# A change to a kernel

A Trainium2 kernel in Tile for eight cores. Each change is traced through the code before it is run; then its result is given, and at the end why.

## The inputs

From the reference program:

~~~python
kernel_name = 'mk_macaron_d1_jaxref_r8_437aff'
~~~

The reference program's inputs, by name, type and shape, before any split over the cores:

~~~text
L0_attn_x: bfloat16 [16, 256, 128]
L0_attn_W_in: bfloat16 [128, 512]
L0_attn_conv_w: bfloat16 [4, 1, 256]
L0_attn_conv_b: bfloat16 [256]
L0_attn_W_x: bfloat16 [256, 96]
L0_attn_W_dt: bfloat16 [64, 256]
L0_attn_b_dt: bfloat16 [256]
L0_attn_A_log: bfloat16 [256, 16]
L0_attn_D: bfloat16 [256]
L0_attn_W_out: bfloat16 [256, 128]
L0_ffn_gate_w: bfloat16 [128, 64]
L0_ffn_gate_b: bfloat16 [64]
L0_ffn_w1: bfloat16 [64, 128, 512]
L0_ffn_b1: bfloat16 [64, 512]
L0_ffn_w2: bfloat16 [64, 512, 128]
L0_ffn_b2: bfloat16 [64, 128]
~~~

## The kernel

This version passes the check below. Parts that the changes do not touch are left out, as marked.

~~~python
from concourse import mybir
import concourse.bass as bass
F32 = mybir.dt.float32
BF = mybir.dt.bfloat16
F16 = mybir.dt.float16
I32 = mybir.dt.int32
U32 = mybir.dt.uint32
A = mybir.AluOpType
AF = mybir.ActivationFunctionType
AX = mybir.AxisListType
RG = [list(range(8))]
LNEXP, GELU = "natural_log_exp_and_others", "gelu_and_others"
R8 = ("core_a", "core_b", "hbm")
def input_shard_spec():
    return {
        "L0_attn_x": (R8, None, None),
        "L0_ffn_w1": (R8, None, None),
        "L0_ffn_b1": (R8, None),
        "L0_ffn_w2": (R8, None, None),
        "L0_ffn_b2": (R8, None),
    }
class K:
    def __init__(self, tc, ins, outs):
        self.tc, self.nc, self.ins, self.outs = tc, tc.nc, ins, outs
    def load(self):
        nc, ins, p = self.nc, self.ins, self.p
        T = lambda shape, dt, name: p.tile(shape, dt, name=name)
# ... lines 28 to 44 left out
        nc.scalar.dma_start(out=self.gw[:], in_=ins["L0_ffn_gate_w"][:, :])
        nc.scalar.dma_start(out=rows[:, 0:64], in_=ins["L0_ffn_gate_b"][:].unsqueeze(0))
        q.dma_start(out=self.b1[:], in_=ins["L0_ffn_b1"][:, :])
        q.dma_start(out=rows[:, 64:1088], in_=ins["L0_attn_conv_w"].rearrange("k o c -> o (k c)"))
        q.dma_start(out=rows[:, 1088:1344], in_=ins["L0_attn_conv_b"][:].unsqueeze(0))
        q.dma_start(out=self.w1[:], in_=ins["L0_ffn_w1"].rearrange("e d h -> d e h"))
        for h in range(2):
            self.load_w2(q, h)
        q.dma_start(out=self.b2[:], in_=ins["L0_ffn_b2"][:, :])
        q.dma_start(out=self.win[:], in_=ins["L0_attn_W_in"][:, :])
    def load_w2(self, q, h):
        q.dma_start(out=self.w2[:, 4 * h:4 * h + 4].rearrange("p e k d -> p e (k d)"),
                    in_=self.ins["L0_ffn_w2"].rearrange("e (p k) d -> p e (k d)", k=4)[:, 4 * h:4 * h + 4])
    def load_rest(self, q):
        ins = self.ins
        q.dma_start(out=self.wx[:], in_=ins["L0_attn_W_x"].rearrange("(m p) c -> p m c", p=128))
        q.dma_start(out=self.wdt[:], in_=ins["L0_attn_W_dt"][:, :])
        q.dma_start(out=self.bdt[:], in_=ins["L0_attn_b_dt"][:].unsqueeze(0))
        q.dma_start(out=self.alog[:], in_=ins["L0_attn_A_log"].rearrange("(m p) n -> p m n", p=128))
        q.dma_start(out=self.dvec[:], in_=ins["L0_attn_D"].rearrange("(m p) -> p m", p=128))
        q.dma_start(out=self.wout[:], in_=ins["L0_attn_W_out"].rearrange("(m p) d -> p m d", p=128))
    def consts(self):
        nc, p = self.nc, self.p
        V, G, S = nc.vector, nc.gpsimd, nc.scalar
        T = lambda shape, dt, name: p.tile(shape, dt, name=name)
        io = lambda t, pat, base=0, cm=0: G.iota(t, pat, base=base, channel_multiplier=cm, allow_small_or_imprecise_dtypes=True)
        S.preload_act_table_set(LNEXP)
        vf = self.vf = T([128, 128], F32, "c_vf")
        io(vf[:], [[1, 128]], 0, -1)
# ... lines 74 to 77 left out
        self.idb = T([128, 128], BF, "idb")
# ... lines 79 to 85 left out
        E = V
# ... lines 87 to 110 left out
        io(self.c64[:], [[0, 8], [1, 64]])
        self.iot = T([128, 512], F16, "iot")
        io(self.iot[:], [[1, 512]])
        self.tokoff = T([128, 8, 4], F32, "tokoff")
        io(self.tokoff[:], [[512, 8], [0, 4]])
# ... lines 116 to 119 left out
        self.shf = T([128, 128], BF, "shf")
        G.tensor_scalar(self.shf[:], df[:], 8.0, None, A.is_equal)
        self.dmx = T([128, 128], BF, "dmx")
        G.tensor_tensor(self.dmx[:], self.idb[:], self.shf[:], A.subtract)
        self.c2 = T([128, 512], BF, "c2")
        G.tensor_tensor(self.c2[:].rearrange("p (e c) -> p e c", e=8), self.c64[:].rearrange("p (e c) -> p e c", e=8),
                        em[:].unsqueeze(2).broadcast_to([128, 8, 64]), A.add)
        self.df, self.dfi = df, dfi
        sk = T([32, 32], F32, "c_sk")
        io(sk[:], [[2, 4], [8, 4], [1, 2]], 0, -1)
        self.s32 = T([32, 32], BF, "s32")
        G.tensor_scalar(self.s32[:], sk[:], 0.0, None, A.is_equal)
        for tb in self.tb[0] + self.tb[1]:
            G.memset(tb[:, :, 134:136], 0.0)
        G.memset(self.g[:], 0.0)
    def consts2(self):
        nc, p = self.nc, self.p
        V, G, S = nc.vector, nc.gpsimd, nc.scalar
        T = lambda shape, dt, name: p.tile(shape, dt, name=name)
        V.tensor_single_scalar(self.dfi[:], self.dfi[:], 7, A.bitwise_and)
        same = T([128, 128], F32, "c_same")
        V.tensor_scalar(same[:], self.dfi[:], 0.0, None, A.is_equal)
        self.mex = T([128, 128], BF, "mex")
        V.scalar_tensor_tensor(self.mex[:], self.df[:], 0.0, same[:], A.is_gt, A.mult)
    def consts_sel(self, a):
        p, S = self.p, self.nc.scalar
        T = lambda shape, dt, name: p.tile(shape, dt, name=name)
        if a == 0:
            self.sel8 = T([8, 512], BF, "sel8")
            S.activation(self.sel8[:].rearrange("p (e c) -> p e c", e=8), self.idb[0:8, 0:8].unsqueeze(2).broadcast_to([8, 8, 64]), AF.Copy)
            self.sel32 = T([32, 4, 512], BF, "sel32")
        for j in (2 * a, 2 * a + 1):
            S.activation(self.sel32[:, j, :].rearrange("p (x c) -> p x c", x=8), self.s32[:, 8 * j:8 * j + 8].unsqueeze(2).broadcast_to([32, 8, 64]), AF.Copy)
    def consts3(self):
        nc, p = self.nc, self.p
        V, G, S = nc.vector, nc.gpsimd, nc.scalar
        T = lambda shape, dt, name: p.tile(shape, dt, name=name)
        V.tensor_scalar(self.dz[:], self.dz[:], self.tf[:, 3:4], None, A.add)
        pid = V.partition_id()
        self.eown = T([128, 8], F32, "eown")
        V.tensor_copy(self.eown[:], self.dz[:, bass.ds(pid * 8, 8)])
    def consts_b1(self):
        nc, P, S = self.nc, self.nc.tensor, self.nc.scalar
        ps = self.psb([128, 32])
        for k in range(4):
            P.transpose(ps[:, 8 * k:8 * k + 8], self.b1[:, k::4], self.idb[0:8, 0:8])
        bt = self.w.tile([128, 32], BF, name="b1t")
        S.activation(bt[:], ps[:], AF.Copy)
        ps = self.psb([32, 128])
        P.transpose(ps[:], bt[:], self.idb[:])
        self.b1k = self.p.tile([32, 128], BF, name="b1k")
        S.activation(self.b1k[:], ps[:], AF.Copy)
    def gate_consts(self):
        nc, p = self.nc, self.p
        V = nc.vector
        T = lambda shape, dt, name: p.tile(shape, dt, name=name)
# ... lines 176 to 185 left out
    def consts_mem(self):
        nc, p = self.nc, self.p
        G = nc.gpsimd
        T = lambda shape, dt, name: p.tile(shape, dt, name=name)
        self.idf = T([128, 128], F32, "idf")
        G.tensor_scalar(self.idf[:], self.vf[:], 0.0, None, A.is_equal)
        self.cm = T([128, 128], BF, "cm")
        G.tensor_scalar(self.cm[:], self.idf[:], -1.0 / 128, None, A.add)
    def consts_mem2(self):
        nc, p = self.nc, self.p
        G = nc.gpsimd
        T = lambda shape, dt, name: p.tile(shape, dt, name=name)
        self.dA = [T([128, 4, 256], BF, f"dA{k}") for k in range(4)]
        for t in self.dA:
            G.memset(t[:, :, 0:1], 0.0)
        self.xpad = [T([128, 259], BF, f"xpad{b}") for b in range(2)]
        for t in self.xpad:
            G.memset(t[:, 0:3], 0.0)
    def consts_mem3(self):
        nc, p = self.nc, self.p
        G = nc.gpsimd
        T = lambda shape, dt, name: p.tile(shape, dt, name=name)
        self.uTz = [T([128, 2, 2, 2, 128], BF, f"uTz{b}") for b in range(2)]
        for t in self.uTz:
            G.memset(t[64:128, 0], 0.0)
            G.memset(t[0:64, 1], 0.0)
    def consts_cw(self):
        nc, S = self.nc, self.nc.scalar
        self.cw = []
        for k in range(2):
            ps = self.ps1()
            nc.tensor.matmul(ps[:], self.one1[:, 0:128], self.rows[:, 64 + 512 * k:576 + 512 * k], start=True, stop=True)
            cw = self.w.tile([128, 512], BF, name=f"cw{k}")
            S.activation(cw[:], ps[:], AF.Copy)
            self.cw.append(cw)
    def consts_wk(self):
        nc, p = self.nc, self.p
        G = nc.gpsimd
        T = lambda shape, dt, name: p.tile(shape, dt, name=name)
        self.wk = T([128, 4, 256], BF, "wk")
        for k in range(2):
            G.tensor_tensor(self.wk[:, 2 * k:2 * k + 2, :], self.win[:, 0:256].unsqueeze(1).broadcast_to([128, 2, 256]),
                            self.cw[k][:].rearrange("p (k c) -> p k c", k=2), A.mult)
    def consts_wk2(self):
        nc, p = self.nc, self.p
        G = nc.gpsimd
        T = lambda shape, dt, name: p.tile(shape, dt, name=name)
        self.wxh = T([128, 2, 96], BF, "wxh")
        G.tensor_scalar(self.wxh[:], self.wx[:], 0.5, None, A.mult)
        self.id64 = T([128, 64], BF, "id64")
        G.tensor_tensor(self.id64[:], self.idb[:, 0:64], self.idb[:, 64:128], A.add)
    def consts_wdt(self):
        nc, p = self.nc, self.p
        P, S = nc.tensor, nc.scalar
        self.wxd = p.tile([128, 2, 256], BF, name="wxd")
        ps = self.psb([64, 2, 128])
        for m in range(2):
            P.transpose(ps[:, m, :], self.wx[:, m, 0:64], self.idb[:])
        self.wxt = self.w.tile([64, 2, 128], BF, name="wxt")
        S.activation(self.wxt[:], ps[:], AF.Copy)
    def consts_wdt2(self):
        P, S = self.nc.tensor, self.nc.scalar
        ps = self.ps1()
        for m in range(2):
            P.matmul(ps[:, 256 * m:256 * m + 256], self.wxt[:, m, :], self.wdt[:], start=True, stop=True)
        S.activation(self.wxd[:].rearrange("p m c -> p (m c)"), ps[:], AF.Copy, scale=0.5)
    def consts_out(self):
        nc, p = self.nc, self.p
        G = nc.gpsimd
        T = lambda shape, dt, name: p.tile(shape, dt, name=name)
        dh = T([128, 2], F32, "dh")
        G.tensor_scalar(dh[:], self.dvec[:], 0.5, None, A.mult)
        self.dd = T([128, 2, 128], BF, "dd")
        for m in range(2):
            G.tensor_scalar(self.dd[:, m], self.idb[:], dh[:, m:m + 1], None, A.mult)
        self.woh = T([128, 2, 128], BF, "woh")
        G.tensor_scalar(self.woh[:], self.wout[:], 0.5, None, A.mult)
    def warm(self, n):
        ps = self.psy()
        for _ in range(n):
            self.nc.tensor.matmul(ps[:], self.onesm[:], self.c64[:], start=True, stop=True)
    def const_A(self):
        S, G = self.nc.scalar, self.nc.gpsimd
        self.Am = self.p.tile([128, 2, 16], F32, name="Am")
        S.activation(self.Am[:], self.alog[:], AF.Exp)
        G.tensor_scalar(self.Am[:], self.Am[:], -1.0, None, A.mult)
    def ps1(self):
        return self.pp.tile([128, 512], F32, name="ps1", tag="ps1", bufs=3)
    def psb(self, shape):
        return self.pp.tile(shape, BF, name="psb", tag="ps1", bufs=3)
    def psy(self):
        return self.pp.tile([128, 512], F32, name="psy", tag="psy", bufs=1)
    def ps2(self):
        return self.pp.tile([128, 1024], F32, name="ps2", tag="ps2", bufs=2)
    def route(self, L, b, xrow, lgmm, cc, then=None):
        nc, w = self.nc, self.w
        V, S, G, P = nc.vector, nc.scalar, nc.gpsimd, nc.tensor
        N = f"{L}{b}"
        bn = w.tile([128, 2, 6], F32, name=f"bn{N}")
        mv = w.tile([128, 2, 2], F32, name=f"mv{N}")
        for i in range(2):
            V.bn_stats(bn[:, i, :], xrow(i))
        for i in range(2):
            V.bn_aggr(mv[:, i, :], bn[:, i, :])
        yield
        rstd = w.tile([128, 2], F32, name=f"rstd{N}")
        S.activation(rstd[:], mv[:, :, 1], AF.Ln, bias=self.eps[:])
        S.activation(rstd[:], rstd[:], AF.Exp, scale=-0.5)
        if then:
            then()
        tb = self.tb[L][b]
        xn = lambda E: [E.tensor_scalar(tb[:, i, 0:128], self.rowsb(L, b, i), mv[:, i, 0:1], rstd[:, i:i + 1], A.subtract, A.mult)
                        for i in range(2)]
        if L == 0:
            xn(G)
        lg = self.ps1()
        for i in range(2):
            lgmm(i, lg[:, 64 * i:64 * i + 64])
        yield
        lo = w.tile([128, 2, 64], F32, name=f"lo{N}")
        m8 = w.tile([128, 2, 8], F32, name=f"m8{N}")
        for i in range(2):
            V.scalar_tensor_tensor(lo[:, i, :], lg[:, 64 * i:64 * i + 64], rstd[:, i:i + 1], self.gb[:], A.mult, A.add)
        for i in range(2):
            V.max(m8[:, i, :], lo[:, i, :])
        mask = w.tile([128, 2, 64], BF, name=f"mask{N}")
        V.tensor_tensor(mask[:], lo[:], m8[:, :, 2:3].broadcast_to([128, 2, 64]), A.is_ge)
        e3 = w.tile([128, 2, 3], F32, name=f"e3{N}")
        V.tensor_tensor(e3[:], m8[:, :, 0:3], m8[:, :, 0:1].broadcast_to([128, 2, 3]), A.subtract)
        ix = w.tile([128, 2, 8], U32, name=f"ix{N}")
        for i in range(2):
            V.max_index(ix[:, i, :], m8[:, i, :], lo[:, i, :])
        cnt = self.cnt[L][b]
        ps = self.ps1()
        P.matmul(ps[0:64, 0:128], mask[:, 0], self.ule[:], start=True, stop=False)
        P.matmul(ps[0:64, 0:128], mask[:, 1], self.ult[:], start=False, stop=True)
        P.matmul(ps[0:64, 128:256], mask[:, 0], self.ule[:], start=True, stop=False)
        P.matmul(ps[0:64, 128:256], mask[:, 1], self.ule[:], start=False, stop=True)
        yield
        S.activation(e3[:], e3[:], AF.Exp)
        S.activation(cnt[:], ps[0:64, 0:256], AF.Copy)
        self.inc[b] = cc.remote_dma_broadcast_einops(self.md[64 * b:64 * b + 64, :], cnt[:], remote_sem=cc.sems[0],
                                                     rearrange="R (S e) t -> S (R e) t", sizes=dict(S=8))
        if L == 1:
            xn(V)
        V.tensor_copy(tb[:, :, 131:134], ix[:, :, 0:3])
        sm = w.tile([128, 2], F32, name=f"sm{N}")
        yield
        V.reduce_sum(sm[:], e3[:], AX.X)
        V.reciprocal(sm[:], sm[:])
        V.scalar_tensor_tensor(tb[:, :, 128:131], e3[:], 0.5, sm[:].unsqueeze(2).broadcast_to([128, 2, 3]), A.mult, A.mult)
        yield
        self.inc[2 + b] = cc.remote_dma_broadcast_einops(
            self.tbl[:].rearrange("(r b p i) f -> b p r (i f)", r=8, b=2, i=2)[b],
            tb[:].rearrange("p i f -> p (i f)"), remote_sem=cc.sems[1], repeat="R p f -> S p R f")
    def experts(self, L, cc, fill=None):
        fill = fill or {}
        run = lambda k: fill[k]() if k in fill else None
        nc, w, tc = self.nc, self.w, self.tc
        V, S, G, P = nc.vector, nc.scalar, nc.gpsimd, nc.tensor
        md, g, tbl, mdx = self.md, self.g, self.tbl, self.mdx
        self.warm(3)
        run("sel0")
        cc.wait_inc(cc.sems[0], self.inc[0] + self.inc[1], acquire=[md[:]])
        px = self.ps1()
        P.matmul(px[:, 0:1], self.mex[:], md[:, 255:256], start=True, stop=True)
        oh = w.tile([128, 512], BF, name="oh")
        pxs = w.tile([128, 1], F32, name="pxs")
        V.tensor_copy(pxs[:], px[:, 0:1])
        V.tensor_scalar(oh[:], self.c2[:], pxs[:], None, A.is_ge)
        run("eown")
        pd = self.ps1()
        P.matmul(pd[:, 0:256], self.dmx[:], md[:], start=True, stop=True)
        P.matmul(pd[:, 256:257], self.shf[:], md[:, 255:256], start=True, stop=True)
        S.activation(mdx[:, 0:257], pd[:, 0:257], AF.Copy)
        run("sel1")
        self.warm(2)
        cl = w.tile([128, 4], F32, name="cl")
        ct = w.tile([128, 4], F32, name="ct")
        tok = w.tile([128, 4], F32, name="tok")
        toki = w.tile([128, 4], U32, name="toki")
        jk = w.tile([128, 256], BF, name="jk")
        jk2 = w.tile([128, 256], BF, name="jk2")
# ... lines 369 to 375 left out
        for q in range(2):
            V.tensor_scalar(cl[:, 2 * q:2 * q + 2], scs[q][:, :, 256], -1.0, self.ccol[:], A.mult, A.add)
        for jj in range(2):
            S.activation(jk2[:], scs[1][:, jj, 0:256], AF.Sign, scale=-1.0, bias=cl[:, 2 + jj:3 + jj], accum_out=ct[:, 2 + jj:3 + jj])
        run("sgn")
        S.preload_act_table_set(GELU)
        for jj in range(2):
            V.tensor_scalar(jk[:], scs[0][:, jj, 0:256], cl[:, jj:jj + 1], None, A.is_le, A.add, accum_out=ct[:, jj:jj + 1])
            V.tensor_tensor(toki[:, jj:jj + 1], ct[:, jj:jj + 1], scs[0][:, jj, 257:258], A.add)
        V.tensor_scalar(ct[:, 2:4], ct[:, 2:4], 0.5, 128.0, A.mult, A.add)
        V.tensor_tensor(toki[:, 2:4], ct[:, 2:4], scs[1][:, :, 257], A.add)
        for q in range(2):
            V.tensor_tensor(tok[:, 2 * q:2 * q + 2], ct[:, 2 * q:2 * q + 2], scs[q][:, :, 257], A.add)
        tks = w.tile([128, 8, 4], F32, name="tks")
        V.tensor_tensor(tks[:], tok[:].unsqueeze(1).broadcast_to([128, 8, 4]), self.tokoff[:], A.subtract)
        tkr, Y = self.tkr[L], self.Y
        cc.wait_inc(cc.sems[1], self.inc[2] + self.inc[3], acquire=[tbl[:]])
        def gather(j):
            G.indirect_dma_start(out=g[:, j, :], out_offset=None, in_=tbl[:, :],
                                 in_offset=bass.IndirectOffsetOnAxis(ap=toki[:, j:j + 1], axis=0),
                                 bounds_check=4095, oob_is_err=False)
        gather(0)
        i0 = cc.remote_dma_broadcast_einops(tkr[:], tks[:], remote_sem=cc.sems[2], rearrange="R p S j -> S p R j")
        for j in range(1, 4):
            gather(j)
        run("wk")
        cc.wait_inc(cc.sems[2], i0, acquire=[tkr[:]])
        gt = w.tile([128, 4], F32, name="gt")
        gm = w.tile([128, 3], F32, name="gm")
        gTs = {}
        def gcopy(j):
            gTs[j] = w.tile([128, 128], BF, name=f"gT{j}")
            V.tensor_copy(gTs[j][:], tp[:, j, :])
            V.scalar_tensor_tensor(gm[:], g[:, j, 131:134], self.eown[:, 2 * j:2 * j + 1], g[:, j, 128:131], A.is_equal, A.mult,
                                   accum_out=gt[:, j:j + 1])
        hps = [self.ps2() for q in range(2)]
        tp = self.psb([128, 4, 128])
        yps = {}
        def bias1(j):
            P.matmul(hps[j // 2][:, 512 * (j % 2):512 * (j % 2) + 512], self.b1k[:], self.sel32[:, j, :], start=True, stop=False)
        def tr(j):
            P.transpose(tp[:, j, :], g[:, j, 0:128], self.idb[:])
        def mm1(j):
            hp = hps[j // 2][:, 512 * (j % 2):512 * (j % 2) + 512]
            gT = gTs[j]
            for k in range(4):
                for e2 in range(2):
                    P.matmul(hp[:, 128 * k + 64 * e2:128 * k + 64 * e2 + 64], self.w1[:, 2 * j + e2, k::4],
                             gT[:, 64 * e2:64 * e2 + 64], start=False, stop=(k == 3 and e2 == 1))
            hT = w.tile([128, 512], BF, name=f"hT{j}")
            S.activation(hT[:], hp, AF.Gelu)
            yp = (self.psy() if j == 2 else self.ps1())[:, 0:128]
            yps[j] = (hT, yp)
        def bias2(j):
            P.matmul(yps[j][1], self.sel8[:, 128 * j:128 * j + 128], self.b2[:], start=True, stop=False)
        def mm2(j):
            hT, yp = yps[j]
            for e2 in range(2):
                for k in range(4):
                    P.matmul(yp[64 * e2:64 * e2 + 64, :], hT[:, 128 * k + 64 * e2:128 * k + 64 * e2 + 64],
                             self.w2[:, 2 * j + e2, k, :], start=False, stop=(k == 3))
            S.activation(self.ysend[L][:, j, :], yp, AF.Copy, scale=gt[:, j:j + 1])
            self.incy = cc.remote_dma_broadcast_einops(Y[j][:], self.ysend[L][:, j, :], remote_sem=cc.sems[3 + j],
                                                       repeat="R p d -> S p R d")
            run(j)
        ohs = iter([(j, r) for j in range(4) for r in range(8)])
        def onehots(n):
            for _ in range(n):
                j, r = next(ohs)
                V.tensor_scalar(self.W[:, j, r, :], self.iot[:], tkr[:, r, j:j + 1], None, A.is_equal)
        for j in range(4):
            bias1(j)
        self.warm(14)
        tr(0)
        onehots(6)
        gcopy(0)
        mm1(0)
        tr(1)
        onehots(4)
        gcopy(1)
        bias2(0)
        mm1(1)
        tr(2)
        onehots(4)
        gcopy(2)
        mm2(0)
        bias2(1)
        mm1(2)
        tr(3)
        onehots(4)
        gcopy(3)
        onehots(14)
        mm2(1)
        bias2(2)
        mm1(3)
        mm2(2)
        bias2(3)
        mm2(3)
    def wait_y(self, cc, q):
        cc.wait_inc(cc.sems[3 + q], self.incy, acquire=[self.Y[q][:]])
    def wt(self, shape, dt, name):
        return self.w.tile(shape, dt, name=name)
    def m_norm(self, b, mid=None):
        V, S, P = self.nc.vector, self.nc.scalar, self.nc.tensor
        pc = self.ps1()
        P.matmul(pc[:, 0:256], self.cm[:], self.x1b[b][:], start=True, stop=True)
        if mid:
            mid(0)
        sq = self.wt([128, 256], BF, f"sq{b}")
        S.activation(sq[:], pc[:, 0:256], AF.Square)
        P.matmul(pc[:, 256:512], self.onesm[:], sq[:], start=True, stop=True)
        if mid:
            mid(1)
        rs = self.wt([128, 256], F32, f"rs{b}")
        S.activation(rs[:], pc[:, 256:512], AF.Ln, bias=self.eps[:])
        S.activation(rs[:], rs[:], AF.Exp, scale=-0.5)
        self.npc, self.nrs = pc, rs
    def m_xp(self, b):
        self.nc.vector.tensor_tensor(self.xpad[b][:, 3:259], self.npc[:, 0:256], self.nrs[:], A.mult)
    def m_cbias(self, b):
        self.pz = []
        for m in range(2):
            pz = self.ps1()
            self.nc.tensor.matmul(pz[:, 0:256], self.rows[:, 1088 + 128 * m:1216 + 128 * m], self.one1[:], start=True, stop=False)
            self.pz.append(pz)
    def m_conv(self, b, m):
        S, P = self.nc.scalar, self.nc.tensor
        xp = self.xpad[b]
        pz = self.pz[m]
        for k in range(4):
            P.matmul(pz[:, 0:256], self.wk[:, k, 128 * m:128 * m + 128], xp[:, k:k + 256], start=False, stop=(k == 3))
        th = self.wt([128, 256], BF, f"th{m}")
        S.activation(th[:], pz[:, 0:256], AF.Tanh, scale=0.5)
        self.nc.vector.scalar_tensor_tensor(self.h2[b][:, m, :], th[:], 1.0, pz[:, 0:256], A.add, A.mult)
    def m_gate(self, b, m):
        S, P = self.nc.scalar, self.nc.tensor
        pz = self.ps1()
        P.matmul(pz[:, 0:256], self.win[:, 256 + 128 * m:384 + 128 * m], self.xpad[b][:, 3:259], start=True, stop=True)
        th = self.wt([128, 256], BF, f"tg{b}{m}")
        S.activation(th[:], pz[:, 0:256], AF.Tanh, scale=0.5)
        self.nc.vector.scalar_tensor_tensor(self.g2[b][:, m, :], th[:], 1.0, pz[:, 0:256], A.add, A.mult)
    def m_proj(self, b):
        nc = self.nc
        V, S, G, P = nc.vector, nc.scalar, nc.gpsimd, nc.tensor
        h2 = self.h2[b]
        self.pd[b] = [None, None]
        def zdt(m):
            z = self.pd[b][m] = self.ps1()[:, 0:256]
            P.matmul(z, self.bdt[:, 128 * m:128 * m + 128], self.one1[:], start=True, stop=False)
            for k in range(2):
                P.matmul(z, self.wxd[:, k, 128 * m:128 * m + 128], h2[:, k, :], start=False, stop=(k == 1))
        zdt(0)
        self.m_sp(b, 0)
        pb = self.ps1()
        for m in range(2):
            P.matmul(pb[0:16, 0:256], self.wxh[:, m, 80:96], h2[:, m, :], start=(m == 0), stop=(m == 1))
        for tt in range(2):
            for m in range(2):
                P.matmul(pb[:, 256 + 16 * tt:272 + 16 * tt], h2[:, m, 128 * tt:128 * tt + 128], self.wxh[:, m, 64:80], start=(m == 0), stop=(m == 1))
        zdt(1)
        C16 = self.wt([16, 256], BF, f"C16{b}")
        S.activation(C16[:], pb[0:16, 0:256], AF.Copy)
        nc.sync.dma_start(out=self.drc[b][:], in_=C16[:])
        for n0 in (0, 4, 8, 12):
            nc.sync.dma_start(out=self.Cb[b][:, n0:n0 + 4, :].rearrange("p n t -> p (n t)"),
                              in_=self.drc[b][n0:n0 + 4, :].rearrange("n t -> (n t)").unsqueeze(0).broadcast_to([128, 1024]))
        Bt = self.wt([128, 2, 16], BF, f"Bt{b}")
        V.tensor_copy(Bt[:].rearrange("p a n -> p (a n)"), pb[:, 256:288])
        self.Bt[b] = Bt
    def m_diag(self, b, gi):
        G = self.nc.gpsimd
        for tt in range(2):
            G.tensor_tensor(self.Dg[b][:, tt, 4 * gi:4 * gi + 4, :], self.id64[:].unsqueeze(1).broadcast_to([128, 4, 64]),
                            self.Bt[b][:, tt, 4 * gi:4 * gi + 4].unsqueeze(2).broadcast_to([128, 4, 64]), A.mult)
    def m_sp(self, b, m):
        S = self.nc.scalar
        z = self.pd[b][m]
        ab = self.ab[m] = self.wt([128, 256], F32, f"ab{m}")
        S.activation(ab[:], z, AF.Abs)
        S.activation(ab[:], ab[:], AF.Exp, scale=-1.0)
        S.activation(ab[:], ab[:], AF.Ln, bias=1.0)
    def m_dt(self, b, m):
        nc = self.nc
        V, P = nc.vector, nc.tensor
        dt = self.dt[b][:, m, :]
        V.scalar_tensor_tensor(dt, self.pd[b][m], 0.0, self.ab[m][:], A.max, A.add)
        u = self.wt([128, 256], BF, f"u{m}")
        V.scalar_tensor_tensor(u[:], dt, 0.5, self.h2[b][:, m, :], A.mult, A.mult)
        pu = self.pu = self.psb([128, 2, 128])
        for tt in range(2):
            P.transpose(pu[:, tt, :], u[:, 128 * tt:128 * tt + 128], self.idb[:])
    def m_uz(self, b, m, e0, e1):
        V, S = self.nc.vector, self.nc.scalar
        uz, pu = self.uTz[b], self.pu
        for h, e in ((0, e0), (1, e1)):
            o, i = uz[64 * h:64 * h + 64, h, m], pu[64 * h:64 * h + 64]
            if e is V:
                V.tensor_copy(o, i)
            else:
                S.activation(o, i, AF.Copy)
    def m_exps(self, g):
        S = self.nc.scalar
        b, m, gi = g // 8, g // 4 % 2, g % 4
        for n in range(4):
            S.activation(self.dA[g % 4][:, n, 1:256], self.dt[b][:, m, 1:256], AF.Exp, scale=self.Am[:, m, 4 * gi + n:4 * gi + n + 1])
    def m_dbu(self, g):
        P = self.nc.tensor
        b, m, gi = g // 8, g // 4 % 2, g % 4
        pq = self.ps2()
        pq4 = pq[:].rearrange("p (n t) -> p n t", n=4)
        for n2 in range(2):
            for tt in range(2):
                for gg in range(2):
                    c0 = 128 * tt + 64 * gg
                    P.matmul(pq4[:, 2 * n2:2 * n2 + 2, c0:c0 + 64], self.uTz[b][:, gg, m, tt, :],
                             self.Dg[b][:, tt, 4 * gi + 2 * n2:4 * gi + 2 * n2 + 2, :], start=True, stop=True)
        self.pq[g] = pq
    def m_scan(self, g, eng=None):
        V, G = self.nc.vector, self.nc.gpsimd
        st = self.w.tile([128, 4, 256], BF, name="st", tag="st", bufs=3)
        V.tensor_tensor_scan(st[:].rearrange("p n t -> p (n t)"), self.dA[g % 4][:].rearrange("p n t -> p (n t)"), self.pq.pop(g)[:], 0.0, A.mult, A.add)
        self.st[g] = st
        self.m_cmul(g, eng or G)
    def m_cmul(self, g, eng):
        b, gi = g // 8, g % 4
        pr = self.w.tile([128, 4, 256], BF, name="pr", tag="pr", bufs=3)
        eng.tensor_tensor(pr[:], self.st.pop(g)[:], self.Cb[b][:, 4 * gi:4 * gi + 4, :], A.mult)
        self.pr[g] = pr
    def m_sum(self, g):
        V, P = self.nc.vector, self.nc.tensor
        b, m, gi = g // 8, g // 4 % 2, g % 4
        if gi == 0:
            self.py = self.psy()
        pr = self.pr.pop(g)
        for n in range(4):
            P.matmul(self.py[:, 0:256], self.idb[:], pr[:, n, :], start=(gi == 0 and n == 0), stop=(gi == 3 and n == 3))
            if gi == 2 and n == 3:
                P.matmul(self.py[:, 0:256], self.dd[:, m, :], self.h2[b][:, m, :], start=False, stop=False)
    def m_yg(self, b, m):
        self.nc.vector.tensor_tensor(self.yg[b][:, m, :], self.py[:, 0:256], self.g2[b][:, m, :], A.mult)
    def m_out(self, b, cc):
        nc = self.nc
        V, S, G, P = nc.vector, nc.scalar, nc.gpsimd, nc.tensor
# ... lines 619 to 633 left out
        def copies():
            for i in range(2):
                S.activation(self.x2r[b][:, i, :], prs[i][:, 0:128], AF.Copy)
        def lgmm(i, out):
            P.matmul(out, x2T[:, i:256:2], self.gwc[:], start=True, stop=True)
        yield from self.route(1, b, lambda i: prs[i][:, 0:128], lgmm, cc, copies)
    def rowsb(self, L, b, i):
        return self.xr[:, 2 * b + i, :] if L == 0 else self.x2r[b][:, i, :]
    def run(self):
        tc, nc = self.tc, self.nc
        ET = mybir.EngineType
        with tc.sbuf_pool(name="sb", bufs=1) as self.p, tc.sbuf_pool(name="wk", bufs=1) as self.w, \
                tc.psum_pool(name="pp", bufs=1) as self.pp, \
                tc.tile_pool(name="dr", bufs=1, space=bass.MemoryType.DRAM) as self.dr, \
                tc.manual_schedule(engines={ET.PE, ET.Activation, ET.DVE, ET.Pool}):
            self.body()
    def body(self):
        tc, nc, p, dr = self.tc, self.nc, self.p, self.dr
        V, S, G, P = nc.vector, nc.scalar, nc.gpsimd, nc.tensor
        T = lambda shape, dt, name: p.tile(shape, dt, name=name)
        two = lambda shape, dt, name: [T(shape, dt, f"{name}{b}") for b in range(2)]
        self.tbl = dr.tile([4096, 136], BF, name="tbl")
        self.drc = [dr.tile([16, 256], BF, name=f"drc{b}") for b in range(2)]
# ... lines 657 to 659 left out
        self.tb = [two([128, 2, 136], BF, f"tb{L}") for L in (0, 1)]
        self.tkr = [T([128, 8, 4], F32, f"tkr{L}") for L in (0, 1)]
        self.ysend = [T([128, 4, 128], BF, f"ys{L}") for L in (0, 1)]
        self.Y = [T([128, 8, 128], BF, f"Y{j}") for j in range(4)]
        self.W = T([128, 4, 8, 512], BF, "W")
# ... lines 665 to 669 left out
        self.h2 = two([128, 2, 256], BF, "h2")
# ... lines 671 to 675 left out
        self.Bt, self.pq, self.pr, self.inc, self.ab, self.st, self.pd = {}, {}, {}, {}, {}, {}, {}
# ... lines 677 to 680 left out
        with tc.collective(replica_groups=RG, shared_outs=shared + [self.tkr[0][:]], sems=7) as cc:
            self.consts()
            self.warm(4)
            tp = self.psb([128, 4, 128])
            for t in range(4):
                P.transpose(tp[:, t, :], self.xr[:, t, :], self.idb[:])
            def lgmm(b):
                def f(i, out):
                    for k in range(2):
                        P.matmul(out, xT[b][:, i:256:2], self.gwh[:, k], start=(k == 0), stop=(k == 1))
                return f
            rt = [self.route(0, b, lambda i, b=b: self.xr[:, 2 * b + i, :], lgmm(b), cc) for b in range(2)]
            xv = lambda b: xT[b][:].rearrange("p (t i) -> p i t", i=2)
            next(rt[0])
            S.activation(xv(0), tp[:, 0:2], AF.Copy)
            self.gate_consts()
            next(rt[0])
            next(rt[1])
            S.activation(xv(1), tp[:, 2:4], AF.Copy)
            next(rt[1])
            self.consts_b1()
            self.warm(2)
            next(rt[0])
            next(rt[1])
            next(rt[0])
            next(rt[1])
            next(rt[0])
            next(rt[0], None)
            next(rt[1])
            next(rt[1], None)
            self.consts2()
            def sgn():
                self.consts_sel(1)
                self.load_rest(nc.scalar)
            def f0():
                self.consts_mem()
            def f2():
                self.consts_mem2()
                self.consts_wdt()
            def f3():
                self.consts_mem3()
                self.consts_wdt2()
            self.experts(0, cc, {"eown": self.consts3, "sel0": self.consts_cw, "sel1": lambda: self.consts_sel(0), "sgn": sgn,
                                 "wk": self.consts_wk, 0: f0, 1: self.consts_wk2, 2: f2, 3: f3})
            po = [self.ps2() for b in range(2)]
            def comb(b, j):
                if j == 0:
                    P.matmul(po[b][:, 0:256], self.idb[:], xT[b][:], start=True, stop=False)
                for r in range(8):
                    P.matmul(po[b][:, 0:256], self.Y[j][:, r, :], self.W[:, j, r, 256 * b:256 * b + 256],
                             start=False, stop=(j == 3 and r == 7))
            S.preload_act_table_set(LNEXP)
            for j in range(3):
                self.wait_y(cc, j)
                comb(0, j)
            self.wait_y(cc, 3)
            comb(0, 3)
            V.tensor_copy(self.x1b[0][:], po[0][:, 0:256])
            self.m_norm(0)
            self.m_cbias(0)
            comb(1, 0)
            self.m_xp(0)
            S.preload_act_table_set(GELU)
            self.m_conv(0, 0)
            self.m_conv(0, 1)
            comb(1, 1)
            S.preload_act_table_set(LNEXP)
            self.m_proj(0)
            self.const_A()
            comb(1, 2)
            for gi in range(4):
                self.m_diag(0, gi)
            self.m_dt(0, 0)
            self.m_uz(0, 0, V, V)
            self.m_exps(0)
            self.m_dbu(0)
            S.activation(self.x1T[0][:], po[0][:, 0:256], AF.Copy)
            self.m_sp(0, 1)
            self.m_exps(1)
            self.m_dbu(1)
            comb(1, 3)
            S.activation(self.x1b[1][:], po[1][:, 0:256], AF.Copy)
            S.activation(self.x1T[1][:], po[1][:, 0:256], AF.Copy)
        self.m_scan(0)
        self.m_dt(0, 1)
# ... lines 766 to 769 left out
        self.m_uz(0, 1, V, V)
        self.m_exps(3)
        self.m_dbu(2)
        S.preload_act_table_set(GELU)
        self.m_scan(2)
        self.consts_out()
        self.m_dbu(3)
# ... lines 777 to 783 left out
        for m in range(2):
            self.m_gate(1, m)
        S.preload_act_table_set(LNEXP)
        self.m_dbu(4)
        self.m_exps(4)
# ... lines 789 to 817 left out
        with tc.collective(replica_groups=RG, shared_outs=shared + [self.tkr[1][:]] + [a[:] for a in allo], sems=10) as cc:
# ... lines 819 to 845 left out
            big = [self.ps2() for b in range(2)]
            def comb(t, j):
                b, i = divmod(t, 2)
                for r in range(8):
                    P.matmul(big[b][:, 512 * i:512 * i + 128], self.W[:, j, r, 256 * b + i:256 * b + 256:2], self.Y[j][:, r, :],
                             start=(j == 0 and r == 0), stop=(j == 3 and r == 7))
            for j in range(3):
                self.wait_y(cc, j)
            for t in range(2):
                for j in range(3):
                    comb(t, j)
            self.wait_y(cc, 3)
            pieces = [(0, (0, 1)), (1, (2,)), (2, (3,))]
            incs = []
# ... lines 860 to 869 left out
            for q, ts in pieces:
                cc.wait_inc(cc.sems[7 + q], incs[q], acquire=[allo[q][:]])
                b, i = divmod(ts[0], 2)
                for h in range(2):
# ... lines 874 to 879 left out
def kernel(tc, ins, outs):
    K(tc, ins, outs).run()
~~~

## The check

Each version is built for the chip and then run in the instruction-level simulator with its race detector on. The run must end, and the outputs must be finite and agree with the reference within bounds. A version can fail by a data race, a semaphore race, a deadlock, NaN or inf, wrong values, a read of memory that it has not written, or a refusal by the build. The simulator fills memory that was never written with NaN and refuses most reads of bytes that still belong to an earlier tile. Tile gives a tile its slot at its first write; tiles of one tag take their slots in the order in which the code first writes them, while other ready work may be reordered; a deadlock over slots is found when the kernel is built.

## Change 1, to the kernel above

~~~diff
--- before.py
+++ after.py
@@ -9,7 +9,7 @@
 AF = mybir.ActivationFunctionType
 AX = mybir.AxisListType
 RG = [list(range(8))]
-LNEXP, GELU = "natural_log_exp_and_others", "gelu_and_others"
+LNEXP, GELU, EXPT = "natural_log_exp_and_others", "gelu_and_others", "exp_and_others"
 R8 = ("core_a", "core_b", "hbm")
 def input_shard_spec():
     return {
@@ -48,8 +48,7 @@
         q.dma_start(out=rows[:, 64:1088], in_=ins["L0_attn_conv_w"].rearrange("k o c -> o (k c)"))
         q.dma_start(out=rows[:, 1088:1344], in_=ins["L0_attn_conv_b"][:].unsqueeze(0))
         q.dma_start(out=self.w1[:], in_=ins["L0_ffn_w1"].rearrange("e d h -> d e h"))
-        for h in range(2):
-            self.load_w2(q, h)
+        self.load_w2(q, 0)
         q.dma_start(out=self.b2[:], in_=ins["L0_ffn_b2"][:, :])
         q.dma_start(out=self.win[:], in_=ins["L0_attn_W_in"][:, :])
     def load_w2(self, q, h):
@@ -131,7 +130,6 @@
         G.tensor_scalar(self.s32[:], sk[:], 0.0, None, A.is_equal)
         for tb in self.tb[0] + self.tb[1]:
             G.memset(tb[:, :, 134:136], 0.0)
-        G.memset(self.g[:], 0.0)
     def consts2(self):
         nc, p = self.nc, self.p
         V, G, S = nc.vector, nc.gpsimd, nc.scalar
@@ -141,14 +139,15 @@
         V.tensor_scalar(same[:], self.dfi[:], 0.0, None, A.is_equal)
         self.mex = T([128, 128], BF, "mex")
         V.scalar_tensor_tensor(self.mex[:], self.df[:], 0.0, same[:], A.is_gt, A.mult)
-    def consts_sel(self, a):
+    def consts_sel8(self):
+        self.sel8 = self.p.tile([8, 512], BF, name="sel8")
+        self.nc.scalar.activation(self.sel8[:].rearrange("p (e c) -> p e c", e=8),
+                                  self.idb[0:8, 0:8].unsqueeze(2).broadcast_to([8, 8, 64]), AF.Copy)
+    def consts_sel(self, js):
         p, S = self.p, self.nc.scalar
-        T = lambda shape, dt, name: p.tile(shape, dt, name=name)
-        if a == 0:
-            self.sel8 = T([8, 512], BF, "sel8")
-            S.activation(self.sel8[:].rearrange("p (e c) -> p e c", e=8), self.idb[0:8, 0:8].unsqueeze(2).broadcast_to([8, 8, 64]), AF.Copy)
-            self.sel32 = T([32, 4, 512], BF, "sel32")
-        for j in (2 * a, 2 * a + 1):
+        if js[0] == 0:
+            self.sel32 = p.tile([32, 4, 512], BF, name="sel32")
+        for j in js:
             S.activation(self.sel32[:, j, :].rearrange("p (x c) -> p x c", x=8), self.s32[:, 8 * j:8 * j + 8].unsqueeze(2).broadcast_to([32, 8, 64]), AF.Copy)
     def consts3(self):
         nc, p = self.nc, self.p
@@ -218,12 +217,13 @@
             cw = self.w.tile([128, 512], BF, name=f"cw{k}")
             S.activation(cw[:], ps[:], AF.Copy)
             self.cw.append(cw)
-    def consts_wk(self):
+    def consts_wk(self, ks):
         nc, p = self.nc, self.p
         G = nc.gpsimd
         T = lambda shape, dt, name: p.tile(shape, dt, name=name)
-        self.wk = T([128, 4, 256], BF, "wk")
-        for k in range(2):
+        if ks[0] == 0:
+            self.wk = T([128, 4, 256], BF, "wk")
+        for k in ks:
             G.tensor_tensor(self.wk[:, 2 * k:2 * k + 2, :], self.win[:, 0:256].unsqueeze(1).broadcast_to([128, 2, 256]),
                             self.cw[k][:].rearrange("p (k c) -> p k c", k=2), A.mult)
     def consts_wk2(self):
@@ -294,13 +294,14 @@
         if then:
             then()
         tb = self.tb[L][b]
-        xn = lambda E: [E.tensor_scalar(tb[:, i, 0:128], self.rowsb(L, b, i), mv[:, i, 0:1], rstd[:, i:i + 1], A.subtract, A.mult)
-                        for i in range(2)]
-        if L == 0:
-            xn(G)
+        xn = lambda E, i: E.tensor_scalar(tb[:, i, 0:128], self.rowsb(L, b, i), mv[:, i, 0:1], rstd[:, i:i + 1], A.subtract, A.mult)
+        if L == 0 and b == 0:
+            xn(G, 0)
+            xn(G, 1)
         lg = self.ps1()
         for i in range(2):
             lgmm(i, lg[:, 64 * i:64 * i + 64])
+        self.xn1 = [lambda: xn(G, 0), lambda: xn(G, 1)]
         yield
         lo = w.tile([128, 2, 64], F32, name=f"lo{N}")
         m8 = w.tile([128, 2, 8], F32, name=f"m8{N}")
@@ -310,11 +311,6 @@
             V.max(m8[:, i, :], lo[:, i, :])
         mask = w.tile([128, 2, 64], BF, name=f"mask{N}")
         V.tensor_tensor(mask[:], lo[:], m8[:, :, 2:3].broadcast_to([128, 2, 64]), A.is_ge)
-        e3 = w.tile([128, 2, 3], F32, name=f"e3{N}")
-        V.tensor_tensor(e3[:], m8[:, :, 0:3], m8[:, :, 0:1].broadcast_to([128, 2, 3]), A.subtract)
-        ix = w.tile([128, 2, 8], U32, name=f"ix{N}")
-        for i in range(2):
-            V.max_index(ix[:, i, :], m8[:, i, :], lo[:, i, :])
         cnt = self.cnt[L][b]
         ps = self.ps1()
         P.matmul(ps[0:64, 0:128], mask[:, 0], self.ule[:], start=True, stop=False)
@@ -322,12 +318,22 @@
         P.matmul(ps[0:64, 128:256], mask[:, 0], self.ule[:], start=True, stop=False)
         P.matmul(ps[0:64, 128:256], mask[:, 1], self.ule[:], start=False, stop=True)
         yield
-        S.activation(e3[:], e3[:], AF.Exp)
         S.activation(cnt[:], ps[0:64, 0:256], AF.Copy)
         self.inc[b] = cc.remote_dma_broadcast_einops(self.md[64 * b:64 * b + 64, :], cnt[:], remote_sem=cc.sems[0],
                                                      rearrange="R (S e) t -> S (R e) t", sizes=dict(S=8))
+        e3 = w.tile([128, 2, 3], F32, name=f"e3{N}")
+        V.tensor_tensor(e3[:], m8[:, :, 0:3], m8[:, :, 0:1].broadcast_to([128, 2, 3]), A.subtract)
+        S.activation(e3[:], e3[:], AF.Exp)
+        ix = w.tile([128, 2, 8], U32, name=f"ix{N}")
+        for i in range(2):
+            V.max_index(ix[:, i, :], m8[:, i, :], lo[:, i, :])
         if L == 1:
-            xn(V)
+            xn(V, 0)
+            xn(V, 1)
+        elif b == 0:
+            self.xn1[0]()
+        else:
+            self.xn1[1]()
         V.tensor_copy(tb[:, :, 131:134], ix[:, :, 0:3])
         sm = w.tile([128, 2], F32, name=f"sm{N}")
         yield
@@ -345,7 +351,6 @@
         V, S, G, P = nc.vector, nc.scalar, nc.gpsimd, nc.tensor
         md, g, tbl, mdx = self.md, self.g, self.tbl, self.mdx
         self.warm(3)
-        run("sel0")
         cc.wait_inc(cc.sems[0], self.inc[0] + self.inc[1], acquire=[md[:]])
         px = self.ps1()
         P.matmul(px[:, 0:1], self.mex[:], md[:, 255:256], start=True, stop=True)
@@ -359,7 +364,7 @@
         P.matmul(pd[:, 256:257], self.shf[:], md[:, 255:256], start=True, stop=True)
         S.activation(mdx[:, 0:257], pd[:, 0:257], AF.Copy)
         run("sel1")
-        self.warm(2)
+        self.warm(1)
         cl = w.tile([128, 4], F32, name="cl")
         ct = w.tile([128, 4], F32, name="ct")
         tok = w.tile([128, 4], F32, name="tok")
@@ -378,7 +383,8 @@
         for jj in range(2):
             S.activation(jk2[:], scs[1][:, jj, 0:256], AF.Sign, scale=-1.0, bias=cl[:, 2 + jj:3 + jj], accum_out=ct[:, 2 + jj:3 + jj])
         run("sgn")
-        S.preload_act_table_set(GELU)
+        if L == 1:
+            S.preload_act_table_set(GELU)
         for jj in range(2):
             V.tensor_scalar(jk[:], scs[0][:, jj, 0:256], cl[:, jj:jj + 1], None, A.is_le, A.add, accum_out=ct[:, jj:jj + 1])
             V.tensor_tensor(toki[:, jj:jj + 1], ct[:, jj:jj + 1], scs[0][:, jj, 257:258], A.add)
@@ -389,6 +395,7 @@
         tks = w.tile([128, 8, 4], F32, name="tks")
         V.tensor_tensor(tks[:], tok[:].unsqueeze(1).broadcast_to([128, 8, 4]), self.tokoff[:], A.subtract)
         tkr, Y = self.tkr[L], self.Y
+        self.tkrL = tkr
         cc.wait_inc(cc.sems[1], self.inc[2] + self.inc[3], acquire=[tbl[:]])
         def gather(j):
             G.indirect_dma_start(out=g[:, j, :], out_offset=None, in_=tbl[:, :],
@@ -398,7 +405,7 @@
         i0 = cc.remote_dma_broadcast_einops(tkr[:], tks[:], remote_sem=cc.sems[2], rearrange="R p S j -> S p R j")
         for j in range(1, 4):
             gather(j)
-        run("wk")
+        run("wk0")
         cc.wait_inc(cc.sems[2], i0, acquire=[tkr[:]])
         gt = w.tile([128, 4], F32, name="gt")
         gm = w.tile([128, 3], F32, name="gm")
@@ -438,39 +445,46 @@
             self.incy = cc.remote_dma_broadcast_einops(Y[j][:], self.ysend[L][:, j, :], remote_sem=cc.sems[3 + j],
                                                        repeat="R p d -> S p R d")
             run(j)
-        ohs = iter([(j, r) for j in range(4) for r in range(8)])
-        def onehots(n):
-            for _ in range(n):
-                j, r = next(ohs)
-                V.tensor_scalar(self.W[:, j, r, :], self.iot[:], tkr[:, r, j:j + 1], None, A.is_equal)
+        if L == 0:
+            onehots = self.onehots(0, 256)
+        else:
+            onehots = self.onehots(0, 512)
+        n0, n1 = ((4, 3), (6, 4))[L]
+        self.warm(5)
         for j in range(4):
             bias1(j)
-        self.warm(14)
+        self.warm(8)
         tr(0)
-        onehots(6)
+        onehots(n0)
         gcopy(0)
         mm1(0)
         tr(1)
-        onehots(4)
+        onehots(n1)
         gcopy(1)
         bias2(0)
         mm1(1)
         tr(2)
-        onehots(4)
+        onehots(n1)
         gcopy(2)
         mm2(0)
         bias2(1)
         mm1(2)
         tr(3)
-        onehots(4)
+        onehots(n1)
         gcopy(3)
-        onehots(14)
+        onehots(32)
         mm2(1)
         bias2(2)
         mm1(3)
         mm2(2)
         bias2(3)
         mm2(3)
+    def onehots(self, t0, t1):
+        it = iter([(j, r) for j in range(4) for r in range(8)])
+        def f(n):
+            for j, r in [x for _, x in zip(range(n), it)]:
+                self.nc.vector.tensor_scalar(self.W[:, j, r, t0:t1], self.iot[:, t0:t1], self.tkrL[:, r, j:j + 1], None, A.is_equal)
+        return f
     def wait_y(self, cc, q):
         cc.wait_inc(cc.sems[3 + q], self.incy, acquire=[self.Y[q][:]])
     def wt(self, shape, dt, name):
@@ -527,11 +541,15 @@
         zdt(0)
         self.m_sp(b, 0)
         pb = self.ps1()
-        for m in range(2):
-            P.matmul(pb[0:16, 0:256], self.wxh[:, m, 80:96], h2[:, m, :], start=(m == 0), stop=(m == 1))
         for tt in range(2):
             for m in range(2):
                 P.matmul(pb[:, 256 + 16 * tt:272 + 16 * tt], h2[:, m, 128 * tt:128 * tt + 128], self.wxh[:, m, 64:80], start=(m == 0), stop=(m == 1))
+        Bt = self.wt([128, 2, 16], BF, f"Bt{b}")
+        V.tensor_copy(Bt[:].rearrange("p a n -> p (a n)"), pb[:, 256:288])
+        self.Bt[b] = Bt
+        pb = self.ps1()
+        for m in range(2):
+            P.matmul(pb[0:16, 0:256], self.wxh[:, m, 80:96], h2[:, m, :], start=(m == 0), stop=(m == 1))
         zdt(1)
         C16 = self.wt([16, 256], BF, f"C16{b}")
         S.activation(C16[:], pb[0:16, 0:256], AF.Copy)
@@ -539,9 +557,6 @@
         for n0 in (0, 4, 8, 12):
             nc.sync.dma_start(out=self.Cb[b][:, n0:n0 + 4, :].rearrange("p n t -> p (n t)"),
                               in_=self.drc[b][n0:n0 + 4, :].rearrange("n t -> (n t)").unsqueeze(0).broadcast_to([128, 1024]))
-        Bt = self.wt([128, 2, 16], BF, f"Bt{b}")
-        V.tensor_copy(Bt[:].rearrange("p a n -> p (a n)"), pb[:, 256:288])
-        self.Bt[b] = Bt
     def m_diag(self, b, gi):
         G = self.nc.gpsimd
         for tt in range(2):
@@ -699,29 +714,34 @@
             S.activation(xv(1), tp[:, 2:4], AF.Copy)
             next(rt[1])
             self.consts_b1()
-            self.warm(2)
+            self.consts_sel((0,))
             next(rt[0])
             next(rt[1])
+            self.consts2()
             next(rt[0])
+            self.consts_sel((1,))
             next(rt[1])
+            self.load_w2(nc.scalar, 1)
+            S.preload_act_table_set(GELU)
             next(rt[0])
             next(rt[0], None)
             next(rt[1])
             next(rt[1], None)
-            self.consts2()
+            G.memset(self.g[:], 0.0)
             def sgn():
-                self.consts_sel(1)
                 self.load_rest(nc.scalar)
-            def f0():
+                self.consts_sel8()
+                self.consts_cw()
+            def f1():
                 self.consts_mem()
-            def f2():
+                self.consts_wk2()
+            def f3():
+                self.consts_wdt2()
                 self.consts_mem2()
-                self.consts_wdt()
-            def f3():
                 self.consts_mem3()
-                self.consts_wdt2()
-            self.experts(0, cc, {"eown": self.consts3, "sel0": self.consts_cw, "sel1": lambda: self.consts_sel(0), "sgn": sgn,
-                                 "wk": self.consts_wk, 0: f0, 1: self.consts_wk2, 2: f2, 3: f3})
+            self.experts(0, cc, {"eown": self.consts3, "sel1": lambda: self.consts_sel((2, 3)), "sgn": sgn,
+                                 "wk0": lambda: self.consts_wk((0,)), 0: lambda: self.consts_wk((1,)), 1: f1,
+                                 2: self.consts_wdt, 3: f3})
             po = [self.ps2() for b in range(2)]
             def comb(b, j):
                 if j == 0:
@@ -730,28 +750,33 @@
                     P.matmul(po[b][:, 0:256], self.Y[j][:, r, :], self.W[:, j, r, 256 * b:256 * b + 256],
                              start=False, stop=(j == 3 and r == 7))
             S.preload_act_table_set(LNEXP)
-            for j in range(3):
+            self.const_A()
+            onehots = self.onehots(256, 512)
+            for j in range(4):
                 self.wait_y(cc, j)
                 comb(0, j)
-            self.wait_y(cc, 3)
-            comb(0, 3)
             V.tensor_copy(self.x1b[0][:], po[0][:, 0:256])
+            onehots(8)
             self.m_norm(0)
             self.m_cbias(0)
             comb(1, 0)
             self.m_xp(0)
-            S.preload_act_table_set(GELU)
+            onehots(4)
+            S.preload_act_table_set(EXPT)
             self.m_conv(0, 0)
+            onehots(2)
             self.m_conv(0, 1)
+            onehots(4)
             comb(1, 1)
             S.preload_act_table_set(LNEXP)
             self.m_proj(0)
-            self.const_A()
+            onehots(2)
             comb(1, 2)
             for gi in range(4):
                 self.m_diag(0, gi)
             self.m_dt(0, 0)
             self.m_uz(0, 0, V, V)
+            onehots(12)
             self.m_exps(0)
             self.m_dbu(0)
             S.activation(self.x1T[0][:], po[0][:, 0:256], AF.Copy)
@@ -770,7 +795,7 @@
         self.m_uz(0, 1, V, V)
         self.m_exps(3)
         self.m_dbu(2)
-        S.preload_act_table_set(GELU)
+        S.preload_act_table_set(EXPT)
         self.m_scan(2)
         self.consts_out()
         self.m_dbu(3)
~~~

### Trace

1. The hunks in order.
 - A new name `EXPT`. `load` keeps `load_w2(q, 0)`; half 1 goes to `nc.scalar` after the routing. The memset of `g` moves from `consts` to just before `experts`.
 - `consts_sel` splits into `consts_sel8` and `consts_sel(js)`; `consts_wk` takes `ks`.
 - `route`: `xn` takes an index, with a shared list `self.xn1`; `e3` and `ix` move behind the count broadcast.
 - `experts`: "sel0" goes; "wk" becomes "wk0"; the GELU preload is limited to L == 1; the warm counts change; `self.tkrL` appears; the one-hot writes become a method `onehots(t0, t1)`, on columns 0:256 for L == 0 and 0:512 for L == 1.
 - `m_proj`: `Bt` moves up and a second `pb` of tag ps1 appears.
 - `body`: calls move; `const_A` moves up; `onehots(256, 512)` is drawn from in parts between the `comb` calls; two preloads become EXPT.

2. `self.xn1` is one attribute set by both generators. Does batch 0 later run batch 1's closure? The order is rt0 to yield 2, then rt1 to yield 2, so the list that remains belongs to b = 1. At segment 4, rt0 runs `self.xn1[0]()`, which writes `tb[0][1][:, 0, 0:128]`, and rt1 runs `self.xn1[1]()`, which writes row 1 of the same tile. Batch 0's rows were written early by `if L == 0 and b == 0`. All four rows are written before the two table broadcasts of segment 5, so the cross-use is intended and complete. For L == 1, `xn(V, 0)` and `xn(V, 1)` keep both rows.

3. Do the moved `e3` and `ix` still precede their readers? `ix` is made in segment 4 before `V.tensor_copy(tb[:, :, 131:134], ix[:, :, 0:3])`; `e3` gets its Exp there and is summed in segment 5. `m8` and `lo` are separately named tiles per batch. The Exp of both batches comes before `S.preload_act_table_set(GELU)`, so the set with exp is still active.

4. Selectors and weights. `consts_sel((0,))` creates `sel32` and writes j = 0, `(1,)` writes j = 1, and "sel1" writes 2 and 3; `bias1(0..3)` comes afterwards. `sel8` is written in `sgn`, before `bias2(0)`. `w2` half 1 is read by `mm2(2)` and `mm2(3)`, well after its DMA in trace order. `cw` is made in `sgn`, `wk` slices 0:2 in "wk0" and 2:4 in `run(0)`, both before `m_conv`. `g` is cleared before the first gather. `mex` is made by `consts2` before its matmul in `experts`. The names all have writers.

5. Table sets. `m_conv` uses Tanh under EXPT; the Trainium skill (ScalarE: Activation LUTs) lists tanh in `exp_and_others`. The Sign calls of the L == 0 `experts` now run with GELU preloaded; whether that set holds Sign is not stated, but the same page says that a back-end pass puts a load before every activation that needs one. At most this would cost time.

6. `m_proj` and ps1 with three slots. First writes come in the order z0, first pb, second pb, z1. With z0 held until `m_dt`, z1 can take the first pb's slot, which the `Bt` copy on VectorE frees. That copy is written before z1's matmuls, and it waits only for the four-matmul group on PE ahead of them. `pu` later can take the second pb's slot once `C16` is copied. No cycle arises from the printed calls; calls for b = 1 are partly left out. The `start` flags in each pb belong to groups that finish one after another, so no open group has its bits cleared.

7. The helper of the one-hots: `[x for _, x in zip(range(n), it)]`. Does a call lose an item at its end? `zip` asks `range(n)` first; when that is exhausted it stops without pulling from `it`. So n calls yield exactly n items, and `onehots(32)` in `experts` just drains the rest. For L == 0 that is 4 + 3 + 3 + 3 = 13, then 19 more: all 32 pairs of columns 0:256. For L == 1, 6 + 4 + 4 + 4 = 18, then 14. `comb(0, j)` reads `256 * b` = 0 to 256, fully written.

8. Columns 256:512 for L == 0. The list runs over (j, r) with index 8j + r. `comb(1, j)` reads `self.W[:, j, r, 256:512]` for r = 0..7, indices 8j to 8j + 7. Is each index written before its read? Counting in program order:
 - `onehots(8)`: indices 0 to 7. `comb(1, 0)` needs 0 to 7: satisfied.
 - `onehots(4)`: 8 to 11. `onehots(2)`: 12 and 13. `onehots(4)`: 14 to 17. `comb(1, 1)` needs 8 to 15: satisfied.
 - `onehots(2)` after `m_proj(0)`: 18 and 19. `comb(1, 2)` needs 16 to 23. Indices 20 to 23, that is j = 2 and r = 4..7, are not written.
 - `onehots(12)`: 20 to 31, after `m_uz(0, 0, V, V)`, and only then `comb(1, 3)`, which is satisfied.

9. Could anything else fill W[:, 2, 4:8, 256:512] earlier? The L == 0 `experts` call covers only `t0:t1` = 0:256, where the old code covered all 512 columns in one operation. The remaining printed writers of W are the two `self.onehots` objects and the L == 1 one, which is in the later collective. No printed line clears W, which is a one-buffer tile of 4 × 8 × 512 × 2 = 32 KiB per partition. The initialisers in the left-out lines cannot be seen; the printed passing code needed none, since its 6 + 4 + 4 + 4 + 14 = 32 one-hots fill everything.

10. Could scheduling rescue the read? Dependencies are taken from the written order: `comb(1, 2)` is written before `onehots(12)`, so the later VectorE writes are a write after a read and wait for the PE reads. No schedule that respects this puts the writes first. The read of four 256-column slices therefore finds bytes never written in this kernel, which the simulator holds as NaN. Those matmuls accumulate into `po[1]`, and `x1b[1]` would carry NaN onward; the read is the earlier event.

11. Remaining places. `const_A` now follows the LNEXP preload and `load_rest` already queued `alog`. `tkrL` is `tkr[0]` throughout the first collective, acquired by the wait on `cc.sems[2]`. The semaphore waits on `cc.sems[3 + q]` for `Y` are unchanged in number, four for q = 0..3.

12. Weighing. The routing, slot and table changes close. One fault stands and is certain on every schedule: after 20 of 32 one-hots, `comb(1, 2)` reads indices 20 to 23, which `onehots(12)` writes only later. The forecast is a read of never-written memory, with NaN in the second batch as its consequence if the read itself goes unreported.

Verdict before the run: it reads memory that it has not written, or goes out of bounds (chance of passing: 4 in 100).

### Result

The version read memory that it had not written, or went out of bounds.

~~~text
concourse.bass_interp.WorkerFailure: Worker process crashed during simulation: 1 (exit code 1), 2 (exit code 1), 3 (exit code 1), 4 (exit code 1), 5 (exit code 1), 6 (exit code 1), 7 (exit code 1), 8 (exit code 1)
Worker 1 raised RuntimeError: Attempt to read data for sbuf tensor W_128 (id: 24) accessed memory that's uninitialized
(The other workers' errors are in this exception's `raised`, and on stderr.)
~~~

## Trying a fix

Steps 8 to 10 already found this fault. `W_128` in the message is the one-buffer tile `W`: `comb(1, 2)` reads indices 16 to 23 of columns 256:512 when `onehots` has written only 0 to 19. Its last draw before that must supply six, not two.

~~~diff
--- before.py
+++ after.py
@@ -771,5 +771,5 @@
             S.preload_act_table_set(LNEXP)
             self.m_proj(0)
-            onehots(2)
+            onehots(6)
             comb(1, 2)
             for gi in range(4):
~~~

The draws before `comb(1, 2)` now come to 8 + 4 + 2 + 4 + 6 = 24, so indices 16 to 23 are written. `onehots(12)` then finds eight left and stops with the iterator, which covers `comb(1, 3)`. No tile, slot or semaphore is added; only four VectorE writes move earlier. The build already accepted the slot order. The remaining risk is a second fault, in values or a race, that the crash hid. Chance of passing: 90 in 100.

The patched version passed the check.

The run confirms that 24 slices written before `comb(1, 2)` are enough; it was not run on a chip. The patch cures the fault and takes nothing out of the change: four one-hots move ahead of that call. The cause's "must supply six, not two" is too strict: any earlier draw could supply the missing four, or `onehots(12)` could stand before `comb(1, 2)`. Its count 12 is now nominal, since eight are left.

## Why change 1 failed

The rule comes from the check and the message: a matmul's read of memory that was never written, like this one of `W`, fails. A slice of `W` therefore has to be written, earlier in the code, before the `comb` call that reads it. Before the change each one-hot wrote all 512 columns inside `experts`, so every slice stood before the first `comb` call, wherever the later calls were placed.

A chip would be harmed too: the code gives the matmuls whatever those bytes hold instead of the one-hots, so batch 1 is summed with wrong selectors. Not run.

The trace in hindsight. Steps 7 to 10 decided it, with step 9 showing that no other printed line fills the missing slices. Three details are false, and none touches the cause. Step 1 puts the load of `w2` half 1 after the routing, but `self.load_w2(nc.scalar, 1)` stands between segments 4 and 5 of `route`; its place ahead of `mm2(2)` in step 4 holds. Step 7 says that n calls yield n items, but it is one call with argument n that does so, while that many are left; its counts hold. Step 2 puts the two table broadcasts in segment 5, but they stand after the fifth `yield` of `route`, in segment 6; its conclusion that all four rows are written before them holds. The result settles the open point of step 9: no left-out line initialises these columns of `W`. Step 5 rested on a back-end pass for Sign, and step 6 leaned on left-out lines for b = 1; the patched version keeps both pieces of code, so neither failed the check.

To carry over. When a bulk write is split into counted portions placed between its readers, add up the portions before each reader and compare the sum with the highest index that reader takes.
